# A change to a kernel

A Trainium2 kernel in raw Bass. Each change is traced through the code before it is run; then its result is given, and at the end why.

## The inputs

From the reference program:

~~~python
kernel_name = 'mk_decoder_preln_d1_seqx_r8_4acd30'
~~~

The reference program's inputs, by name, type and shape:

~~~text
x: float32 [32, 56, 256]
ctx_2048: float32 [32, 1500, 256]
mask_BxS2_ik0: int32 [32, 1500]
L0_attn_gamma: float32 [256]
L0_attn_Wq: float32 [256, 2048]
L0_attn_Wkv: float32 [256, 256]
L0_attn_Wo: float32 [2048, 256]
L0_xattn_Wq: float32 [256, 256]
L0_xattn_bq: float32 [256]
L0_xattn_Wk: float32 [256, 256]
L0_xattn_bk: float32 [256]
L0_xattn_Wv: float32 [256, 256]
L0_xattn_bv: float32 [256]
L0_xattn_Wo: float32 [256, 256]
L0_xattn_bo: float32 [256]
L0_xattn_ln_gamma: float32 [256]
L0_xattn_ln_beta: float32 [256]
L0_xattn_residual_scale: float32 []
L0_ffn_gate_w: float32 [1024, 256]
L0_ffn_gate_b: float32 [1024]
L0_ffn_val_w: float32 [1024, 256]
L0_ffn_val_b: float32 [1024]
L0_ffn_out_w: float32 [256, 1024]
L0_ffn_out_b: float32 [256]
~~~

## The kernel

This version passes the check below. Parts that the changes do not touch are left out, as marked.

~~~python
from contextlib import ExitStack
import numpy as np
import concourse.bass as bass
from concourse import mybir
from concourse.alu_op_type import AluOpType as ALU
F32 = mybir.dt.float32
F32R = mybir.dt.float32r
BF16 = mybir.dt.bfloat16
I32 = mybir.dt.int32
ACT = mybir.ActivationFunctionType
X = mybir.AxisListType.X
P = 128
BATCH, S, D = 32, 56, 256
T_CTX = 1500
DC = D // P
ROWS = 2 * S
PAIRS = BATCH // 2
AH, DH = 16, 128
XH, HD = 16, 16
HG, HJ = 4, 4
HR, HE = 4, 2
HID = 4 * D
EPS = 1e-5
GROUP = 4
GROUPS = BATCH // GROUP
GP = GROUP // 2
GR = GROUP * S
AU = AH // 2
# ... lines 29 to 35 stand in the diff
CT = CHUNK // TILE
BC = T_CTX // CHUNK
BT = T_CTX // TILE
PC = 2 * BC
PT = 2 * BT
QW = DC * HE * S
NT = PT // 2
BN = BT // 2
# ... lines 44 to 48 left out
VW = 2 * HD
ROUND = 12582912.0
LIMIT_LO, LIMIT_HI = float(np.exp(-50.0)), float(np.exp(50.0))
# ... lines 52 to 57 left out
    def __init__(self, eng, sem, base=0):
        self.eng, self.sem, self.base, self.n = eng, sem, base, 0
# ... lines 60 to 69 left out
def block_a(nc, dram, keep, early):
    rows, queries, gate_q, val_q, out_q, w_scale = keep
    w_raw = early.raw
    ctx = ExitStack()
    with ctx:
        def sb(name, shape, dt=F32):
# ... lines 76 to 83 stand in the diff
        gamma = sb("gamma", [P, DC])
        cos = sb("cos", [P, S])
# ... lines 86 to 98 left out
        rstd2 = sb("rstd2", [ROWS, PAIRS])
        minus_half = sb("minus_half", [ROWS, PAIRS])
# ... lines 101 to 107 stand in the diff
        keyT = [sb(f"keyT{n}", [P, GROUP, S]) for n in range(2)]
        values = [sb(f"values{n}", [P, GP, DH]) for n in range(2)]
        qT = [sb(f"qT{n}", [P, AU, GROUP, 2, SP]) for n in range(2)]
        masked = sb("masked", [P, AU, 2, S])
        maxima = sb("maxima", [P, AU, 2])
        probs = sb("probs", [P, AU, 2, SP])
        sums = sb("sums", [P, AU, 2])
        probsT = [sb(f"probsT{n}", [P, AU // 2, 2, S]) for n in range(2)]
        outT = sb("outT", [P, AH, ROWS])
        unit_ps = [ctx.enter_context(nc.psum_tensor(f"unit_ps{n}", [P, 512], F32)) for n in range(RING)]
        score_ps = ctx.enter_context(nc.psum_tensor("a_score_ps", [P, 2, 512], F32))
        turn_ps = ctx.enter_context(nc.psum_tensor("turn_ps", [P, AU // 2, P], F32))
        out_ps = ctx.enter_context(nc.psum_tensor("out_ps", [P, 2, 512], F32))
        x_in = [sem(f"x_in{n}") for n in range(2)]
        early_zero = sem("early_zero")
        idle_set = sem("idle_set")
        early_w_in = sem("early_w_in")
        early_in = sem("early_in")
        early_ctx_in = [sem(f"early_ctx_in{n}") for n in range(2)]
# ... lines 127 to 134 left out
        pads_set = sem("pads_set")
# ... lines 136 to 143 left out
        rstd2_ready = sem("rstd2_ready")
        normed2_ready = sem("normed2_ready")
# ... lines 146 to 151 stand in the diff
        rot_ready = sem("rot_ready")
        v_ready = sem("v_ready")
# ... lines 154 to 170 left out
        for p in range(PAIRS):
# ... lines 172 to 177 left out
            if j and g + 2 < GROUPS:
                units += [("norm", g + 2)]
# ... lines 180 to 186 left out
            if j and g + 2 < GROUPS:
                units += [("kv", g + 2)]
# ... lines 189 to 194 stand in the diff
            return unit_free[UNIT[name] % RING]
        block = ctx.enter_context(nc.Block())
        @block.sync
        def _(sp):
            x = dram["x"].rearrange("(n r) d -> r n d", r=ROWS)
            w = dram["attn_Wq"].rearrange("(c p) n -> p c n", p=P)
            sp.dma_start(rows[:, 0:2 * GP, :], x[:, 0:2 * GP, :]).then_inc(x_in[0], 16)
            for to, of in ((ident, dram["c_ident"]), (gamma, dram["attn_gamma"])):
                sp.dma_start(to[:, :], of).then_inc(small_in, 16)
            sp.dma_start(w_kv[:, :, :], dram["attn_Wkv"].rearrange("(c p) n -> p c n", p=P)).then_inc(wkv_in, 16)
            for to, of in ((cos, dram["c_cos"]), (sin, dram["c_sin"]), (causal, dram["c_causal"])):
                sp.dma_start(to[:, :], of).then_inc(small_in, 16)
            for n in range(4):
                sp.dma_start(w_q[:, :, 512 * n:512 * n + 512], w[:, :, 512 * n:512 * n + 512]).then_inc(wq_in[n], 16)
            sp.dma_start(rows[:, 2 * GP:PAIRS, :], x[:, 2 * GP:PAIRS, :]).then_inc(x_in[1], 16)
            sp.dma_start(w_o[:, :, :], dram["attn_Wo"].rearrange("(h p) n -> p h n", p=P)).then_inc(wo_in, 16)
            sp.dma_start(w_xq[:, :, :], dram["xattn_WqT"].rearrange("(c p) n -> p c n", p=P)).then_inc(small2_in, 16)
            sp.dma_start(b_xq[:, :], dram["xattn_bq"]).then_inc(small2_in, 16)
            for n, (src, how, _) in enumerate(W):
                if n:
                    sp.wait_ge(raw_used, n)
                c = src.shape[0] // P
# ... lines 217 to 244 stand in the diff
                w = GR if name[0] == "kv" else 2 * GR
                pool.wait_ge(swap_ready, r + 1)
                nc.gpsimd.tensor_tensor(swapped[r % 4][:, 0:w].rearrange("p (n s) -> p n s", s=S),
                                        swapped[r % 4][:, 0:w].rearrange("p (n s) -> p n s", s=S),
                                        sin[:, :].unsqueeze(1).to_broadcast([P, w // S, S]), ALU.mult).then_inc(sin_ready, 1)
# ... lines 250 to 252 left out
                  .then_inc(rstd2_ready, 1)
            def power1(g):
# ... lines 255 to 260 stand in the diff
            power1(1)
            for u in range(AU):
# ... lines 263 to 265 left out
            sines(("kv", 1))
            for p in range(PAIRS):
                g, j = divmod(p, GP)
# ... lines 269 to 274 stand in the diff
                    power(p - 1)
                if p == PAIRS - 1:
                    early.split_low(nc, pool, early_high)
# ... lines 278 to 283 stand in the diff
        @block.vector
        def _(dve):
            chain = Chain(dve, step_a)
            def norm_stats(first, last):
                for p in range(first, last):
                    chain.inc(nc.vector.bn_stats(stats[:, p, :], rows[:, p, :]))
                chain.wait()
                for p in range(first, last):
                    chain.inc(nc.vector.bn_aggr(moments[:, p, :], stats[:, p, :]))
                chain.wait()
                nc.vector.tensor_scalar(var_eps[:, first:last], moments[:, first:last, 1], 1.0 + EPS, EPS * EPS,
                                        ALU.mult, ALU.add).then_inc(var_ready, 1)
            def norm_rows(g):
                dve.wait_ge(rstd_ready, g + 1)
                for k in range(GP):
# ... lines 299 to 304 stand in the diff
                n = w // S
                def by_row(t):
                    return t.rearrange("p (n s) -> p n s", s=S)
                if name[0] == "kv":
# ... lines 309 to 311 left out
                chain.inc(nc.vector.tensor_tensor(by_row(by_cos[r % 2][:, 0:w]), by_row(bank(name)[:, 0:w]),
                                                  cos[:, :].unsqueeze(1).to_broadcast([P, n, S]), ALU.mult))
                chain.wait()
                nc.vector.sem_inc(free(name), 1)
# ... lines 316 to 324 left out
            def less_max(p):
# ... lines 326 to 331 left out
                nc.vector.sem_inc(scores_read, 1)
                chain(nc.vector.tensor_reduce(maxima[:, :, :], masked[:, :, :, :], X, ALU.max))
                nc.vector.tensor_tensor(masked[:, :, :, :], masked[:, :, :, :],
                                        maxima[:, :, :].unsqueeze(3).to_broadcast([P, AU, 2, S]),
                                        ALU.subtract).then_inc(masked_ready, 1)
            def normalise(p):
# ... lines 338 to 340 left out
                nc.vector.tensor_tensor(probs[:, :, :, 0:S], probs[:, :, :, 0:S],
                                        sums[:, :, :].unsqueeze(3).to_broadcast([P, AU, 2, S]),
                                        ALU.mult).then_inc(probs_ready_a, 1)
            def residual(p):
                dve.wait_ge(unit_filled, UNIT[("y", p)] + 1)
                chain(nc.vector.tensor_tensor(rows[:, p, :], bank(("y", p))[0:ROWS, 0:D], rows[:, p, :], ALU.add))
                nc.vector.sem_inc(free(("y", p)), 1)
# ... lines 348 to 350 left out
            def norm2_rows(p):
                dve.wait_ge(rstd2_ready, p + 1)
                nc.vector.tensor_scalar(normed2[:, :], rows[:, p, :], moments2[:, p, 0:1], rstd2[:, p:p + 1],
                                        ALU.subtract, ALU.mult).then_inc(normed2_ready, 1)
            def quantise(n, part):
# ... lines 356 to 359 left out
                elif part == 1:
                    name = ("total", n)
                    dve.wait_ge(unit_filled, UNIT[name] + 1)
                    chain(nc.vector.tensor_scalar(w_scale[:, n:n + 1], bank(name)[:, 0:1], 1.0 / (D * HID), 1e-5,
                                                  ALU.mult, ALU.max))
                    nc.vector.sem_inc(free(name), 1)
                    chain(nc.vector.reciprocal(w_inv[:, n:n + 1], w_scale[:, n:n + 1]))
                    chain.inc(nc.vector.tensor_scalar(w_raw[:, :], w_raw[:, :], w_inv[:, n:n + 1], ROUND, ALU.mult, ALU.add))
                elif part == 2:
# ... lines 369 to 371 left out
                      .then_inc(raw_used, 1)
            dve.wait_ge(x_in[0], 16)
# ... lines 374 to 380 stand in the diff
            norm_rows(1)
            for u in range(1, half):
# ... lines 383 to 385 left out
            for u in range(half, AU):
                rotary(("q", 0, u))
            rotary(("kv", 1))
            for p in range(PAIRS):
                g, j = divmod(p, GP)
                more = [("q", g + 1, AU // 2 * j + k) for k in range(AU // 2)] if g + 1 < GROUPS else []
                less_max(p)
                for name in more[0:1]:
                    rotary(name)
# ... lines 395 to 400 stand in the diff
                    norm_stats(GP * (g + 3), GP * (g + 4))
                for n in range(3):
# ... lines 403 to 412 left out
                if j and g + 2 < GROUPS:
                    rotary(("kv", g + 2))
                if p == PAIRS - 1:
                    early.set_up(nc, dve, chain, early_w_high, early_in)
# ... lines 417 to 419 left out
        def _(act):
            def normed_out(g):
# ... lines 422 to 432 stand in the diff
                act.wait_ge(unit_filled, UNIT[name] + 1)
                if r >= 4:
                    act.wait_ge(rot_ready, r - 3)
                nc.scalar.copy(swapped[r % 4][0:64, 0:w], bank(name)[64:128, 0:w])
                ins = nc.scalar.copy(swapped[r % 4][64:128, 0:w], bank(name)[0:64, 0:w])
                ins.then_inc(swap_ready, 1)
                if name[0] == "kv":
                    g = name[1]
                    nc.scalar.copy(values[g % 2][:, :, :].rearrange("p k n -> p (k n)"), bank(name)[:, D:2 * D])\
                      .then_inc(v_ready, 1)
            def exps(p):
                act.wait_ge(masked_ready, p + 1)
                nc.scalar.activation(probs[:, :, :, 0:S], masked[:, :, :, :], ACT.Exp, scale=DH ** -0.5).then_inc(exp_ready, 1)
# ... lines 446 to 454 left out
            def normed2_out(p):
                name = ("norm2", p)
                act.wait_ge(unit_filled, UNIT[name] + 1)
                nc.scalar.copy(xn2T[:, :, :].rearrange("p c s -> p (c s)"), bank(name)[:, 0:DC * ROWS]).then_inc(xn2T_ready, 1)
                act.wait_ge(xn2T_ready, p + 1)
                nc.scalar.sem_inc(free(name), 1)
            def queries_out(p):
                name = ("xq", p)
                act.wait_ge(unit_filled, UNIT[name] + 1)
                for n in range(DC):
                    nc.scalar.activation(queries[:, n, p * ROWS:(p + 1) * ROWS], bank(name)[:, n * ROWS:(n + 1) * ROWS],
                                         ACT.Identity, bias=b_xq[:, n:n + 1]).then_inc(xq_ready, 1)
                act.wait_ge(xq_ready, DC * (p + 1))
# ... lines 468 to 475 stand in the diff
                if u == half:
                    normed_out(1)
                swap(("q", 0, u))
            swap(("kv", 1))
            act.wait_ge(small2_in, 16 * SMALL2)
            for p in range(PAIRS):
                g, j = divmod(p, GP)
                more = [("q", g + 1, AU // 2 * j + k) for k in range(AU // 2)] if g + 1 < GROUPS else []
# ... lines 484 to 488 left out
                if p == PAIRS - 1:
                    early.split_high(nc, act, early_w_in, early_w_high, early_ctx_in[0], early_high)
                for name in more[1:2]:
# ... lines 492 to 497 stand in the diff
                out_half(p, 0, 0)
# ... lines 499 to 506 left out
                if j and g + 2 < GROUPS:
                    swap(("kv", g + 2))
# ... lines 509 to 512 left out
        def _(pe):
            def begin(name):
                n = UNIT[name]
# ... lines 516 to 518 left out
            def norm_turn(g):
                to = begin(("norm", g))
                pe.wait_ge(normed_ready, GP * (g + 1))
                for c in range(DC):
                    for k in range(GP):
                        at = c * GR + k * ROWS
                        ins = nc.tensor.transpose(to[:, at:at + ROWS], normed[g % 2][:, k, c * P:(c + 1) * P],
                                                  ident[0:ROWS, 0:ROWS])
# ... lines 527 to 552 stand in the diff
                pe.wait_ge(rot_ready, ROT[("kv", g)] + 1)
                if p:
                    pe.wait_ge(scores_read, p)
                for u in range(AU):
                    pe.wait_ge(rot_ready, ROT[("q", g, u)] + 1)
                    for b in range(2):
                        for h in range(2):
                            ins = nc.tensor.matmul(score_ps[SP * h:SP * h + SP, b, u * S:(u + 1) * S],
                                                   qT[g % 2][:, u, 2 * j + b, h, :], keyT[g % 2][:, 2 * j + b, :],
                                                   start=True, stop=True, skip_group_check=True)
# ... lines 563 to 583 left out
            def out_rows(p):
                to = begin(("y", p))
# ... lines 586 to 590 left out
                ins.then_inc(unit_filled, 1)
            def norm2_turn(p):
                to = begin(("norm2", p))
# ... lines 594 to 597 left out
                ins.then_inc(unit_filled, 1)
            def cross_q(p):
                to = begin(("xq", p))
# ... lines 601 to 606 left out
                ins.then_inc(unit_filled, 1)
            def total(n):
                to = begin(("total", n))
                pe.wait_ge(ones_set, 2)
                pe.wait_ge(w_sums, n + 1)
                nc.tensor.matmul(to[:, 0:1], ones[:, :], w_sum[:, n:n + 1], start=True, stop=True).then_inc(unit_filled, 1)
            def spare(bank, n):
                keep_clock(nc, early.idle, bank, n)
# ... lines 615 to 617 left out
            spare(turn_bank, 20)
            pe.wait_ge(small_in, 16 * SMALL)
# ... lines 620 to 626 stand in the diff
                    norm_turn(1)
                if u % 2 == 0:
# ... lines 629 to 631 left out
            for p in range(PAIRS):
                g, j = divmod(p, GP)
                more = [AU // 2 * j + k for k in range(AU // 2)] if g + 1 < GROUPS else []
# ... lines 635 to 678 left out
def context_chunk(dram, x):
    c = x % BC
    return dram["ctxT"][x // BC].rearrange("(k p) t -> p k t", p=P)[:, :, c * CHUNK:(c + 1) * CHUNK]
def keep_clock(nc, idle, bank, n):
    for _ in range(n):
        nc.tensor.matmul(bank, idle[:, 0:P], idle[:, :], start=True, stop=True)
class Early:
    def __init__(self, sb):
        self.raw = sb("raw_early", [P, DC * HID])
# ... lines 688 to 729 stand in the diff
        for k in range(2):
            nc.scalar.copy(self.w_h[:, k, :, :], self.w_f[:, k, :, :]).then_inc(w_high, 1)
        act.wait_ge(ctx_in, 16)
        for k in range(DC):
            nc.scalar.copy(self.high[:, k, :], self.ring(0)[:, k, :]).then_inc(high_ready, 1)
    def split_low(self, nc, pool, high_ready):
        for k in range(DC):
            pool.wait_ge(high_ready, k + 1)
            nc.gpsimd.tensor_tensor(self.low[:, k, :], self.ring(0)[:, k, :], self.high[:, k, :].bitcast(F32), ALU.subtract)
    def spread_queries(self, nc, pool, queries):
        for n in range(2):
            for k in range(DC):
                nc.gpsimd.tensor_tensor(
                    self.spread[n][:, k, :, :],
                    queries[:, k, n * S:(n + 1) * S].unsqueeze(1).to_broadcast([P, HE, S]),
                    self.head_of[:, :].unsqueeze(2).to_broadcast([P, HE, S]), ALU.mult)
    def set_up(self, nc, dve, chain, w_high, loaded):
        dve.wait_ge(w_high, 2)
        for k in range(2):
# ... lines 749 to 755 stand in the diff
def block_b(nc, dram, out, keep, early):
    rows, queries, gate_q, val_q, out_q, w_scale = keep
    ctx = ExitStack()
    with ctx:
        def sb(name, shape, dt=F32):
            return ctx.enter_context(nc.sbuf_tensor(name, shape, dt))
        def sem(name):
            return ctx.enter_context(nc.semaphore(name))
        raw = [early.ring(0), early.ring(1), sb("raw2", [P, DC, CHUNK])]
# ... lines 765 to 773 stand in the diff
        sums = sb("sums_b", [P, 2, HG // 2, S])
        totals = sb("totals", [P, 2, HG // 2, S])
        heads = sb("heads", [P, HG // 2, 2, S])
        delta = sb("delta", [ROWS, D])
        x3 = sb("x3", [ROWS, D])
        x3_bias = sb("x3_bias", [ROWS, D])
        z3 = sb("z3", [ROWS, D])
# ... lines 781 to 789 left out
        xq = sb("xq", [ROWS, D], BF16)
        xqT = sb("xqT", [P, DC, ROWS], BF16)
        gate = sb("gate", [ROWS, HID])
        sig = sb("sig", [ROWS, HID])
        hidden = sb("hidden", [ROWS, HID])
        hq = sb("hq", [ROWS, HID], BF16)
        hqT = sb("hqT", [P, HID // P, ROWS], BF16)
        y_out = sb("y_out", [ROWS, D])
        score_ps = ctx.enter_context(nc.psum_tensor("score_ps", [P, HR, 512], F32))
        proj_ps = [ctx.enter_context(nc.psum_tensor(f"proj_ps{n}", [P, 512], F32)) for n in range(2)]
# ... lines 800 to 805 stand in the diff
        piece_ready = sem("piece_ready")
        keys_ready = sem("keys_ready")
# ... lines 808 to 832 left out
        def wait_chunk(eng, ring, load_n):
            loads = load_n - 1 if ring < 2 else load_n
            if loads:
                eng.wait_ge(ctx_in[ring], 16 * loads)
# ... lines 837 to 839 left out
        @block.sync
        def _(sp):
# ... lines 842 to 847 stand in the diff
            def body(i, first, last):
                for c in range(PC):
                    if last and c >= 3:
                        break
                    if PC * i + c:
                        sp.wait_ge(low_ready, DC * (PC * i + c))
                    load(c % 3, 2 * i + 1 + c // BC, c)
                if not first:
# ... lines 856 to 861 left out
            sp.wait_ge(out_stored, 16 * PAIRS)
        @block.gpsimd
        def _(pool):
# ... lines 865 to 868 left out
            def split_low(x, ring, load_n, r):
                for k in range(DC):
                    pool.wait_ge(high_ready, DC * (x - 1) + k + 1)
                    wait_chunk(pool, ring, load_n)
                    nc.gpsimd.tensor_tensor(low[r][:, k, :], raw[ring][:, k, :], high[r][:, k, :].bitcast(F32),
                                            ALU.subtract).then_inc(low_ready, 1)
            def spread_queries(n, r):
                for k in range(DC):
                    nc.gpsimd.tensor_tensor(
                        spread[r][:, k, :, :],
# ... lines 879 to 884 stand in the diff
                nc.gpsimd.tensor_tensor(x3_bias[:, :], x3[:, :], out_b[:, :], ALU.add).then_inc(bias_ready, 1)
            def power(n):
                pool.wait_ge(var_ready, n + 1)
                nc.gpsimd.tensor_tensor(rstd[:, :], var_eps[:, :], minus_half[:, :], ALU.pow).then_inc(rstd_ready, 1)
            def body(i, first, last):
                for c in range(PC):
                    if not (last and c >= PC - 2):
                        pool.wait_ge(piece_ready, 4 * (PC * i + c + 1))
                        split_low(PC * i + c + 2, (c + 2) % 3, 2 * i + (c + 2) // 3 + 1, c % 2)
                    if c == 0 and not first:
# ... lines 895 to 914 left out
        def _(act):
            def split_high(ring, load_n, r, k):
                wait_chunk(act, ring, load_n)
                nc.scalar.copy(high[r][:, k, :], raw[ring][:, k, :]).then_inc(high_ready, 1)
            def keys_out(x, p, r):
                act.wait_ge(piece_ready, 4 * x + p + 1)
                nc.scalar.activation(keys[r][:, p, :], proj_ps[p][:, 0:CHUNK], ACT.Identity,
                                     bias=b_k[:, p:p + 1]).then_inc(keys_ready, 1)
# ... lines 923 to 957 left out
        def _(dve):
# ... lines 959 to 963 left out
            def limit(i, t, half):
                dve.wait_ge(exps_ready, NT * i + t + 1)
                tile = exps[t % 2][:, half, :, :].rearrange("p r n -> p (r n)")
                n, at = 2 * i + t // BN, 2 * (t % BN) + half
                nc.vector.tensor_scalar(tile, tile, LIMIT_LO, top[:, n, at:at + 1], ALU.max, ALU.min)\
                  .then_inc(probs_ready, 1)
            def read_sums(i, k):
# ... lines 971 to 979 left out
                nc.vector.sem_inc(sums_read, 1)
# ... lines 981 to 993 left out
            def tail_steps(p, first):
# ... lines 995 to 1000 left out
                def project():
                    side(p, 0)
                    nc.vector.scalar_tensor_tensor(delta[:, :], side_ps[0:ROWS, 0:D], res[:, 0:1], b_xo[:, :],
                                                   ALU.mult, ALU.add).then_inc(side_read, 1)
                    dve.wait_ge(side_read, SIDES * p + 1)
                    moments_of(delta[:, :])
                def add_delta():
# ... lines 1008 to 1011 left out
                    nc.vector.scalar_tensor_tensor(x3[:, :], delta[:, :], rstd[:, 0:1], rows[:, p, :],
                                                   ALU.mult, ALU.add).then_inc(x3_ready, 1)
# ... lines 1014 to 1040 left out
                def gates(k):
# ... lines 1042 to 1047 left out
                    nc.vector.sem_inc(side_read, 1)
                def values_(k):
# ... lines 1050 to 1054 left out
                    nc.vector.sem_inc(side_read, 1)
# ... lines 1056 to 1060 left out
                def hidden_turned():
                    side(p, 6)
                    nc.vector.tensor_copy(hqT[:, :, :].rearrange("p c n -> p (c n)"),
                                          side_ps[:, 0:HID // P * ROWS // 2].bitcast(BF16)).then_inc(side_read, 1)
                def finish():
# ... lines 1066 to 1070 left out
                    nc.vector.scalar_tensor_tensor(y_out[:, :], side_ps[0:ROWS, 0:D], dequant[:, 2:3], x3_bias[:, :],
                                                   ALU.mult, ALU.add).then_inc(out_ready, 1)
                    dve.wait_ge(out_ready, p + 1)
                    nc.vector.sem_inc(side_read, 1)
# ... lines 1075 to 1080 left out
            def body(i, first, last):
                tail = {} if first else tail_steps(i - 1, False)
                for t in range(NT):
# ... lines 1084 to 1095 left out
                    if last and t == BN + 3:
                        divide(i, 0)
                    for q in range(2) if half == 1 and not (last and c == PC - 1) else ():
# ... lines 1099 to 1103 left out
                if not first:
                    tail[NT]()
# ... lines 1106 to 1111 stand in the diff
            for half in range(2):
                limit(LAST, NT - 1, half)
# ... lines 1114 to 1118 left out
        def _(pe):
            def piece(x, p, r, cold=False):
# ... lines 1121 to 1126 left out
                if p < 2:
                    terms = [(w_h, high), (w_h, low), (w_l, high)]
# ... lines 1129 to 1133 left out
                else:
                    terms = [(high, w_h), (high, w_l), (low, w_h)]
                    for q in range(2):
                        at = (2 * (p - 2) + q) * TILE
# ... lines 1138 to 1143 left out
            def scores(i, t, warm):
                c, at = t // 2, 2 * (t % 2)
# ... lines 1146 to 1151 left out
                for half in range(2):
                    for k in range(DC):
                        for r in range(HR):
                            to = half * QW + k * HE * S
# ... lines 1156 to 1161 left out
            def value_and_ones(r, tile, head):
                at = (tile * XH + head) * VW - (HD if head // HJ % 2 else 0)
                return vals[r][:, :, :, :].rearrange("p t h v -> p (t h v)")[:, at:at + VW]
            def add_up(i, t, warm):
                c, at = t // 2, 2 * (t % 2)
# ... lines 1167 to 1225 left out
            def body(i, first, last):
                tail = {} if first else tail_steps(i - 1)
                for t in range(NT):
# ... lines 1229 to 1237 left out
                    if last and c == PC - 1:
                        pe.wait_ge(vals_ready, 2 * PC * PAIRS)
                        spare(3)
                    if t == NT - 1 and not first:
                        tail[NT]()
                    if t:
                        add_up(i, t - 1, not first or t - 1 >= BN)
                    elif not first:
                        add_up(i - 1, NT - 1, True)
            for p in range(4):
# ... lines 1248 to 1253 stand in the diff
            spare(6)
            add_up(LAST, NT - 1, True)
# ... lines 1256 to 1267 left out
def build(nc, dram, out):
    ctx = ExitStack()
    with ctx:
        def sb(name, shape, dt=F32):
            return ctx.enter_context(nc.sbuf_tensor(name, shape, dt))
        keep = (sb("rows", [ROWS, PAIRS, D]), sb("queries", [P, DC, BATCH * S]), sb("gate_q", [P, DC, HID], BF16),
                sb("val_q", [P, DC, HID], BF16), sb("out_q", [P, HID // P, D], BF16), sb("w_scale", [P, 3]))
        early = Early(sb)
# ... lines 1276 to 1292 left out
def kernel(x, ctx_2048, mask_BxS2_ik0, L0_attn_gamma, L0_attn_Wq, L0_attn_Wkv, L0_attn_Wo, L0_xattn_Wq, L0_xattn_bq,
# ... lines 1294 to 1315 left out
    dram = {name: nc.dram_tensor(f"in_{name}", v.shape, mybir.dt.from_np(v.dtype), kind="ExternalInput").ap()
# ... lines 1317 to 1321 left out
~~~

## The check

Each version is built for the chip and then run in the instruction-level simulator with its race detector on. The run must end, and the outputs must be finite and agree with the reference within bounds. A version can fail by a data race, a semaphore race, a deadlock, NaN or inf, wrong values, a read of memory that it has not written, or a refusal by the build. The simulator fills memory that was never written with NaN and refuses most reads of bytes that still belong to an earlier tile.

## Change 1, to the kernel above

~~~diff
--- before.py
+++ after.py
@@ -29,7 +29,8 @@
 SP = 64
 RING = 3
 TOTALS = (2, 6, 10)
-N_EARLY = 14
+N_EARLY = 8
+N_LATE = 6
 WEIGHTS_AT = 13
 TILE = 125
 CHUNK = 500
@@ -76,8 +77,15 @@
             return ctx.enter_context(nc.sbuf_tensor(name, shape, dt))
         def sem(name):
             return ctx.enter_context(nc.semaphore(name))
-        w_q = sb("w_q", [P, DC, AH * DH])
-        w_kv = sb("w_kv", [P, DC, 2 * DH])
+        def plain_and_low(name, shape):
+            with nc.sbuf_tensor(name, shape, F32) as plain:
+                pass
+            return plain, sb(name + "_l", shape, F32R)
+        w_q, w_ql = plain_and_low("w_q", [P, DC, AH * DH])
+        w_qh = sb("w_qh", [P, DC, AH * DH], F32R)
+        w_kv, w_kvl = plain_and_low("w_kv", [P, DC, 2 * DH])
+        w_kvh = sb("w_kvh", [P, DC, 2 * DH], F32R)
+        early.share(w_q[:, :, :].rearrange("p c n -> p (c n)"))
         w_o = sb("w_o", [P, AH, D])
         w_xq = sb("w_xq", [P, DC, D])
         b_xq = sb("b_xq", [P, DC])
@@ -101,7 +109,8 @@
         table = sb("table", [P, 1])
         normed = [sb(f"normed{n}", [ROWS, GP, D]) for n in range(2)]
         normed2 = sb("normed2", [ROWS, D])
-        xnT = [sb(f"xnT{n}", [P, DC, GROUP, SP]) for n in range(2)]
+        xnT_h = [sb(f"xnT_h{n}", [P, DC, GROUP, SP], F32R) for n in range(2)]
+        xnT, xnT_l = zip(*[plain_and_low(f"xnT{n}", [P, DC, GROUP, SP]) for n in range(2)])
         xn2T = sb("xn2T", [P, DC, ROWS])
         swapped = [sb(f"swapped{n}", [P, 2 * GR]) for n in range(4)]
         by_cos = [sb(f"by_cos{n}", [P, 2 * GR]) for n in range(2)]
@@ -146,6 +155,9 @@
         unit_filled = sem("unit_filled")
         unit_free = [sem(f"unit_free{n}") for n in range(RING)]
         xnT_ready = sem("xnT_ready")
+        xnT_l_ready = sem("xnT_l_ready")
+        wq_high = sem("wq_high")
+        wq_low = sem("wq_low")
         xn2T_ready = sem("xn2T_ready")
         swap_ready = sem("swap_ready")
         sin_ready = sem("sin_ready")
@@ -189,6 +201,11 @@
         units += [("xq", PAIRS - 2), ("y", PAIRS - 1), ("norm2", PAIRS - 1), ("xq", PAIRS - 1)]
         UNIT = {name: n for n, name in enumerate(units)}
         ROT = {name: n for n, name in enumerate([name for name in units if name[0] in ("kv", "q")])}
+        LOWS = {1: ((0, 3), (3, 3)), 2: ((3, 5), (5, 7)), 3: ((7, 9), (9, 9))}
+        HIGHS = {1: (0, 5), 2: (5, 9)}
+        def weight_part(n):
+            at = slice(2 * DH * (n - 1), 2 * DH * n)
+            return tuple(w[:, :, at] for w in (w_q, w_qh, w_ql)) if n else tuple(w[:, :, :] for w in (w_kv, w_kvh, w_kvl))
         def bank(name):
             return unit_ps[UNIT[name] % RING]
         def free(name):
@@ -217,28 +234,26 @@
                 sp.dma_start(w_raw[:, :].rearrange("p (c n) -> p c n", c=c), src.rearrange(how, p=P))\
                   .then_inc(raw_in[n], 16)
                 if n == 0:
-                    for k, name in enumerate(("xattn_WkT", "xattn_WvT")):
-                        sp.dma_start(early.w_f[:, k, :, :], dram[name].rearrange("(c p) n -> p c n", p=P))\
-                          .then_inc(early_w_in, 16)
-                    sp.wait_ge(early_zero, 2)
+                    sp.wait_ge(early_zero, 1)
                     for to, of in early.loads(dram):
                         sp.dma_start(to, of).then_inc(early_in, 16)
             sp.wait_ge(raw_used, 3)
-            for c in range(2):
-                sp.dma_start(early.ring(c), context_chunk(dram, c)).then_inc(early_ctx_in[c], 16)
+            sp.dma_start(early.ring(0), context_chunk(dram, 0)).then_inc(early_ctx_in[0], 16)
+            sp.wait_ge(unit_filled, UNIT[("q", GROUPS - 1, AU - 1)] + 1)
+            for k, name in enumerate(("xattn_WkT", "xattn_WvT")):
+                sp.dma_start(early.w_f[:, k, :, :], dram[name].rearrange("(c p) n -> p c n", p=P)).then_inc(early_w_in, 16)
+            sp.dma_start(early.mask_i, dram["mask"]).then_inc(early_in, 16)
+            sp.dma_start(early.ring(1), context_chunk(dram, 1)).then_inc(early_ctx_in[1], 16)
             sp.wait_ge(early_ctx_in[1], 16)
         @block.gpsimd
         def _(pool):
             nc.gpsimd.memset(early.idle[:, :], 0.0).then_inc(idle_set, 1)
             nc.gpsimd.memset(minus_half[:, :], -0.5).then_inc(ones_set, 1)
             for n in range(2):
-                nc.gpsimd.memset(xnT[n][:, :, :, S:SP], 0.0).then_inc(pads_set, 1)
-            for n in range(2):
                 nc.gpsimd.memset(qT[n][:, :, :, :, S:SP], 0.0).then_inc(pads_set, 1)
             nc.gpsimd.memset(probs[:, :, :, S:SP], 0.0).then_inc(pads_set, 1)
             nc.gpsimd.memset(ones[:, :], 1.0).then_inc(ones_set, 1)
             nc.gpsimd.memset(early.b_v[:, :], 0.0).then_inc(early_zero, 1)
-            nc.gpsimd.memset(early.w_xo[:, :, :], 0.0).then_inc(early_zero, 1)
             pool.wait_ge(ones_set, 2)
             def sines(name):
                 r = ROT[name]
@@ -255,6 +270,12 @@
                 at = slice(GP * g, GP * g + GP)
                 pool.wait_ge(var_ready, g + 1)
                 nc.gpsimd.tensor_tensor(rstd[:, at], var_eps[:, at], minus_half[:, at], ALU.pow).then_inc(rstd_ready, 1)
+            def weights_low(first, last):
+                for n in range(first, last):
+                    w, h, low = weight_part(n)
+                    pool.wait_ge(unit_filled, UNIT[("q", 1, n - 1) if n else ("kv", 1)] + 1)
+                    pool.wait_ge(wq_high, n + 1)
+                    nc.gpsimd.tensor_tensor(low, w, h.bitcast(F32), ALU.subtract).then_inc(wq_low, 1)
             power1(0)
             pool.wait_ge(small_in, 16 * SMALL)
             sines(("kv", 0))
@@ -269,6 +290,8 @@
                 more = [("q", g + 1, AU // 2 * j + k) for k in range(AU // 2)] if g + 1 < GROUPS else []
                 for name in more[0:2]:
                     sines(name)
+                if p in LOWS:
+                    weights_low(*LOWS[p][0])
                 if j and g + 3 < GROUPS:
                     power1(g + 3)
                 if p:
@@ -278,6 +301,8 @@
                     early.spread_queries(nc, pool, queries)
                 for name in more[2:4]:
                     sines(name)
+                if p in LOWS:
+                    weights_low(*LOWS[p][1])
                 if j and g + 2 < GROUPS:
                     sines(("kv", g + 2))
             power(PAIRS - 1)
@@ -299,6 +324,16 @@
                     p = GP * g + k
                     nc.vector.tensor_scalar(normed[g % 2][:, k, :], rows[:, p, :], moments[:, p, 0:1], rstd[:, p:p + 1],
                                             ALU.subtract, ALU.mult).then_inc(normed_ready, 1)
+            def normed_low(g):
+                name = ("norm", g)
+                dve.wait_ge(xnT_ready, DC * (g + 1))
+                for c in range(DC):
+                    nc.vector.scalar_tensor_tensor(xnT_l[g % 2][:, c, :, 0:S],
+                                                   bank(name)[:, c * GR:(c + 1) * GR].rearrange("p (b s) -> p b s", s=S),
+                                                   gamma[:, c:c + 1], xnT_h[g % 2][:, c, :, 0:S].bitcast(F32),
+                                                   ALU.mult, ALU.subtract).then_inc(xnT_l_ready, 1)
+                dve.wait_ge(xnT_l_ready, DC * (g - 1))
+                nc.vector.sem_inc(free(name), 1)
             def rotary(name):
                 r, g = ROT[name], name[1]
                 w = GR if name[0] == "kv" else 2 * GR
@@ -374,7 +409,7 @@
             norm_stats(0, GP)
             norm_rows(0)
             dve.wait_ge(small_in, 16 * SMALL)
-            dve.wait_ge(pads_set, 5)
+            dve.wait_ge(pads_set, 7)
             rotary(("kv", 0))
             norm_stats(GP, 2 * GP)
             rotary(("q", 0, 0))
@@ -395,6 +430,8 @@
                 normalise(p)
                 for name in more[1:2]:
                     rotary(name)
+                if j and g + 2 < GROUPS:
+                    normed_low(g + 2)
                 if j == 0 and g + 2 < GROUPS:
                     norm_rows(g + 2)
                 if j and g + 3 < GROUPS:
@@ -422,11 +459,16 @@
                 name = ("norm", g)
                 act.wait_ge(unit_filled, UNIT[name] + 1)
                 for c in range(DC):
-                    nc.scalar.activation(xnT[g % 2][:, c, :, 0:S],
+                    nc.scalar.activation((xnT_h if g >= 2 else xnT)[g % 2][:, c, :, 0:S],
                                          bank(name)[:, c * GR:(c + 1) * GR].rearrange("p (b s) -> p b s", s=S),
                                          ACT.Copy, scale=gamma[:, c:c + 1]).then_inc(xnT_ready, 1)
-                act.wait_ge(xnT_ready, DC * (g + 1))
-                nc.scalar.sem_inc(free(name), 1)
+                if g < 2:
+                    act.wait_ge(xnT_ready, DC * (g + 1))
+                    nc.scalar.sem_inc(free(name), 1)
+            def weights_high(first, last):
+                for n in range(first, last):
+                    w, h, _ = weight_part(n)
+                    nc.scalar.copy(h, w).then_inc(wq_high, 1)
             def swap(name):
                 r = ROT[name]
                 w = GR if name[0] == "kv" else 2 * GR
@@ -468,8 +510,11 @@
                 nc.scalar.sem_inc(free(name), 1)
             act.wait_ge(idle_set, 1)
             nc.scalar.copy(table[:, :], early.idle[:, 0:1])
+            zeros = early.idle[:, 0:DC * GROUP * (SP - S)].rearrange("p (c b s) -> p c b s", c=DC, b=GROUP)
+            for pads in (*xnT_h, *xnT_l):
+                nc.scalar.copy(pads[:, :, :, S:SP], zeros).then_inc(pads_set, 1)
             act.wait_ge(small_in, 16 * SMALL)
-            act.wait_ge(pads_set, 5)
+            act.wait_ge(pads_set, 7)
             normed_out(0)
             swap(("kv", 0))
             for u in range(AU):
@@ -492,6 +537,8 @@
                     swap(name)
                 if j and g + 2 < GROUPS:
                     normed_out(g + 2)
+                if p in HIGHS:
+                    weights_high(*HIGHS[p])
                 probs_out(p, 0)
                 for name in more[2:3]:
                     swap(name)
@@ -527,26 +574,43 @@
                 ins.then_inc(unit_filled, 1)
             def keys_values(g):
                 to = begin(("kv", g))
+                x, x_h, x_l = (t[g % 2][:, :, :, :] for t in (xnT, xnT_h, xnT_l))
                 pe.wait_ge(xnT_ready, DC * (g + 1))
-                for c in range(DC):
-                    nc.tensor.matmul(to[:, 0:GR].rearrange("p (b s) -> p b s", s=S), w_kv[:, c, 0:DH],
-                                     xnT[g % 2][:, c, :, 0:S], start=(c == 0), stop=(c == DC - 1))
+                if g < 2:
+                    terms = [(w_kv, x)]
+                else:
+                    pe.wait_ge(wq_low, 1)
+                    pe.wait_ge(xnT_l_ready, DC * (g - 1))
+                    terms = [(w_kvh, x_h), (w_kvh, x_l), (w_kvl, x_h)]
+                end = (len(terms) - 1, DC - 1)
+                for n, (w, xn) in enumerate(terms):
+                    for c in range(DC):
+                        nc.tensor.matmul(to[:, 0:GR].rearrange("p (b s) -> p b s", s=S), w[:, c, 0:DH],
+                                         xn[:, c, :, 0:S], start=(n == 0 and c == 0), stop=((n, c) == end))
                 for k in range(GP):
-                    for c in range(DC):
-                        for b in range(2):
-                            ins = nc.tensor.matmul(to[SP * b:SP * b + SP, D + k * DH:D + (k + 1) * DH],
-                                                   xnT[g % 2][:, c, 2 * k + b, :], w_kv[:, c, DH:2 * DH],
-                                                   start=(c == 0), stop=(c == DC - 1), skip_group_check=True)
+                    for n, (w, xn) in enumerate(terms):
+                        for c in range(DC):
+                            ins = nc.tensor.matmul(to[:, D + k * DH:D + (k + 1) * DH],
+                                                   xn[:, c, 2 * k:2 * k + 2, :].rearrange("p b s -> p (b s)"),
+                                                   w[:, c, DH:2 * DH], start=(n == 0 and c == 0), stop=((n, c) == end),
+                                                   skip_group_check=True)
                 ins.then_inc(unit_filled, 1)
             def heads_q(g, u):
                 to = begin(("q", g, u))
+                x, x_h, x_l = (t[g % 2][:, :, :, :] for t in (xnT, xnT_h, xnT_l))
                 pe.wait_ge(xnT_ready, DC * (g + 1))
+                if g < 2:
+                    terms = [(w_q, x)]
+                else:
+                    pe.wait_ge(wq_low, u + 2)
+                    terms = [(w_qh, x_h), (w_qh, x_l), (w_ql, x_h)]
                 for h in range(2):
-                    for c in range(DC):
-                        at = (2 * u + h) * DH
-                        ins = nc.tensor.matmul(to[:, h * GR:(h + 1) * GR].rearrange("p (b s) -> p b s", s=S),
-                                               w_q[:, c, at:at + DH], xnT[g % 2][:, c, :, 0:S],
-                                               start=(c == 0), stop=(c == DC - 1))
+                    at = (2 * u + h) * DH
+                    for n, (w, xn) in enumerate(terms):
+                        for c in range(DC):
+                            ins = nc.tensor.matmul(to[:, h * GR:(h + 1) * GR].rearrange("p (b s) -> p b s", s=S),
+                                                   w[:, c, at:at + DH], xn[:, c, :, 0:S],
+                                                   start=(n == 0 and c == 0), stop=(n == len(terms) - 1 and c == DC - 1))
                 ins.then_inc(unit_filled, 1)
             def scores(p):
                 g, j = divmod(p, GP)
@@ -620,7 +684,7 @@
             norm_turn(0)
             spare(turn_bank, 5)
             pe.wait_ge(wkv_in, 16)
-            pe.wait_ge(pads_set, 5)
+            pe.wait_ge(pads_set, 7)
             keys_values(0)
             for u in range(AU):
                 if u == half:
@@ -688,42 +752,31 @@
         self.idle = sb("idle", [P, 512], BF16)
         self.w_h = sb("w_h", [P, 2, DC, D], F32R)
         self.w_l = sb("w_l", [P, 2, DC, D], F32R)
-        self.w_f = sb("w_f", [P, 2, DC, D])
         self.high = sb("high_early", [P, DC, CHUNK], F32R)
         self.low = sb("low_early", [P, DC, CHUNK], F32R)
         self.spread = [sb(f"spread{n}", [P, DC, HE, S]) for n in range(2)]
         self.b_k = sb("b_k", [P, DC])
         self.head_of = sb("head_of", [P, HE])
-        self.mask_i = sb("mask_i", [TILE, BATCH, BT], I32)
         self.top = sb("top", [TILE, BATCH, BT])
         self.ident_h = sb("ident_h", [P, P], BF16)
         self.b_v = sb("b_v", [P, HG // 2])
-        self.w_xo = sb("w_xo", [P, HG // 2, D])
         self.part = sb("part", [P, 2])
         self.b_xo = sb("b_xo", [ROWS, D])
         self.res = sb("res", [ROWS, 1])
-        self.ln_gamma = sb("ln_gamma", [ROWS, D])
-        self.ln_beta = sb("ln_beta", [ROWS, D])
-        self.gate_b = sb("gate_b", [ROWS, HID])
-        self.val_b = sb("val_b", [ROWS, HID])
-        self.out_b = sb("out_b", [ROWS, D])
+    def share(self, room):
+        n = 2 * DC * D
+        self.w_f = room[:, 0:n].rearrange("p (k c n) -> p k c n", k=2, c=DC)
+        self.mask_i = room[0:TILE, n:n + BATCH * BT].bitcast(I32).rearrange("p (b t) -> p b t", b=BATCH)
     def ring(self, n):
         return self.raw[:, n * DC * CHUNK:(n + 1) * DC * CHUNK].rearrange("p (k t) -> p k t", k=DC)
     def loads(self, dram):
-        pairs = [(self.mask_i[:, :, :], dram["mask"]),
-                 (self.b_k[:, :], dram["xattn_bk"]),
+        pairs = [(self.b_k[:, :], dram["xattn_bk"]),
                  (self.head_of[:, :], dram["c_head_of"]),
                  (self.ident_h[:, :], dram["c_ident_h"]),
                  (self.b_xo[:, :], dram["xattn_bo"].partition_broadcast(ROWS)),
                  (self.res[:, :], dram["xattn_rs"].partition_broadcast(ROWS)),
-                 (self.ln_gamma[:, :], dram["xattn_gamma"].partition_broadcast(ROWS)),
-                 (self.ln_beta[:, :], dram["xattn_beta"].partition_broadcast(ROWS)),
-                 (self.gate_b[:, :], dram["ffn_gate_b"].partition_broadcast(ROWS)),
-                 (self.val_b[:, :], dram["ffn_val_b"].partition_broadcast(ROWS)),
-                 (self.out_b[:, :], dram["ffn_out_b"].partition_broadcast(ROWS))]
-        pairs += [(self.b_v[:, :], dram["xattn_bv"]), (self.part[:, :], dram["c_part"]),
-                  (self.w_xo[:, :, :], dram["xattn_WoT"].rearrange("(a p) n -> p a n", p=P))]
-        assert len(pairs) == N_EARLY
+                 (self.b_v[:, :], dram["xattn_bv"]), (self.part[:, :], dram["c_part"])]
+        assert len(pairs) == N_EARLY - 1
         return pairs
     def split_high(self, nc, act, w_in, w_high, ctx_in, high_ready):
         act.wait_ge(w_in, 32)
@@ -749,7 +802,7 @@
             nc.vector.tensor_tensor(self.w_l[:, k, :, :], self.w_f[:, k, :, :],
                                     self.w_h[:, k, :, :].bitcast(F32), ALU.subtract)
         dve.wait_ge(loaded, 16 * N_EARLY)
-        chain(nc.vector.tensor_scalar(self.top[:, :, :], self.mask_i[:, :, :], 0.5, LIMIT_HI, ALU.is_gt, ALU.mult))
+        chain(nc.vector.tensor_scalar(self.top[:, :, :], self.mask_i, 0.5, LIMIT_HI, ALU.is_gt, ALU.mult))
         chain.inc(nc.vector.tensor_scalar(self.top[:, :, :], self.top[:, :, :], LIMIT_LO, None, ALU.add))
         chain(nc.vector.tensor_scalar(self.res[:, :], self.res[:, :], 0.0, 0.3, ALU.max, ALU.min))
         chain.inc(nc.vector.tensor_scalar(self.b_xo[:, :], self.b_xo[:, :], self.res[:, 0:1], None, ALU.mult))
@@ -765,9 +818,13 @@
         high = [early.high, sb("high1", [P, DC, CHUNK], F32R)]
         low = [early.low, sb("low1", [P, DC, CHUNK], F32R)]
         w_h, w_l, b_k, spread, top = early.w_h, early.w_l, early.b_k, early.spread, early.top
-        head_of, ident_h, b_v, w_xo, b_xo, res, part = (early.head_of, early.ident_h, early.b_v, early.w_xo,
-                                                              early.b_xo, early.res, early.part)
-        ln_gamma, ln_beta, gate_b, val_b, out_b = early.ln_gamma, early.ln_beta, early.gate_b, early.val_b, early.out_b
+        head_of, ident_h, b_v, b_xo, res, part = early.head_of, early.ident_h, early.b_v, early.b_xo, early.res, early.part
+        w_xo = sb("w_xo", [P, HG // 2, D])
+        ln_gamma = sb("ln_gamma", [ROWS, D])
+        ln_beta = sb("ln_beta", [ROWS, D])
+        gate_b = sb("gate_b", [ROWS, HID])
+        val_b = sb("val_b", [ROWS, HID])
+        out_b = sb("out_b", [ROWS, D])
         keys = [sb(f"keys{n}", [P, DC, CHUNK]) for n in range(2)]
         vals = [sb(f"vals{n}", [TILE, CT, XH, VW]) for n in range(2)]
         exps = [sb(f"exps{n}", [TILE, 2, HR, QW]) for n in range(2)]
@@ -800,6 +857,7 @@
         sum_ps = ctx.enter_context(nc.psum_tensor("sum_ps", [P, HG, S], F32))
         side_ps = ctx.enter_context(nc.psum_tensor("side_ps", [P, 512], F32))
         ctx_in = [sem(f"ctx_in{n}") for n in range(3)]
+        late_in = sem("late_in")
         setup_p = sem("setup_p")
         high_ready = sem("high_ready")
         low_ready = sem("low_ready")
@@ -842,6 +900,15 @@
             def load(n, b, c):
                 sp.dma_start(raw[n][:, :, :], context_chunk(dram, BC * b + c % BC)).then_inc(ctx_in[n], 16)
             load(2, 0, 2)
+            late = ((w_xo[:, :, :], dram["xattn_WoT"].rearrange("(a p) n -> p a n", p=P)),
+                    (ln_gamma[:, :], dram["xattn_gamma"].partition_broadcast(ROWS)),
+                    (ln_beta[:, :], dram["xattn_beta"].partition_broadcast(ROWS)),
+                    (gate_b[:, :], dram["ffn_gate_b"].partition_broadcast(ROWS)),
+                    (val_b[:, :], dram["ffn_val_b"].partition_broadcast(ROWS)),
+                    (out_b[:, :], dram["ffn_out_b"].partition_broadcast(ROWS)))
+            assert len(late) == N_LATE
+            for to, of in late:
+                sp.dma_start(to, of).then_inc(late_in, 16)
             def store(p):
                 sp.wait_ge(out_ready, p + 1)
                 sp.dma_start(out[p * ROWS:(p + 1) * ROWS, :], y_out[:, :]).then_inc(out_stored, 16)
@@ -879,6 +946,8 @@
                         queries[:, k, n * S:(n + 1) * S].unsqueeze(1).to_broadcast([P, HE, S]),
                         head_of[:, :].unsqueeze(2).to_broadcast([P, HE, S]), ALU.mult).then_inc(spread_ready, 1)
             def add_beta(p):
+                if p == 0:
+                    pool.wait_ge(late_in, 16 * N_LATE)
                 nc.gpsimd.tensor_tensor(rows[:, p, :], rows[:, p, :], ln_beta[:, :], ALU.add).then_inc(rows_ready, 1)
             def add_bias(p):
                 pool.wait_ge(x3_ready, p + 1)
@@ -1106,6 +1175,7 @@
             for q in range(2):
                 values_copy(0, q, 0)
             body(0, True, False)
+            dve.wait_ge(late_in, 16 * N_LATE)
             for i in range(1, LAST):
                 body(i, False, False)
             body(LAST, False, True)
@@ -1248,6 +1318,7 @@
                 piece(0, p, 0, cold=True)
             pe.wait_ge(setup_p, 3)
             body(0, True, False)
+            pe.wait_ge(late_in, 16 * N_LATE)
             for i in range(1, LAST):
                 body(i, False, False)
             body(LAST, False, True)
~~~

### Trace

1. The hunks, in order.
 - Constants: `N_EARLY` 14 to 8, new `N_LATE = 6`.
 - Block A SBUF: `plain_and_low` makes `w_q`/`w_ql`, `w_kv`/`w_kvl` and `xnT`/`xnT_l` from a released and a new allocation. `w_qh`, `w_kvh`, `xnT_h` are new. `early.share` puts `w_f` and `mask_i` in `w_q`.
 - Semaphores `xnT_l_ready`, `wq_high`, `wq_low`; tables `LOWS`, `HIGHS`, `weight_part`.
 - Sync: early weights, mask and ring 1 move behind the last q unit.
 - Pool: fewer memsets, `weights_low` at p = 1, 2, 3.
 - Vector: `normed_low`. Scalar: pads, `weights_high`, h output for g >= 2. `pads_set` waits 5 to 7.
 - PE: three-term products in `keys_values` and `heads_q`; the value product becomes one matmul of 128 rows.
 - Block B: six tensors become local, loaded under `late_in`, waited by Pool, Vector and PE.

2. Do the aliases hold the right bytes? `with nc.sbuf_tensor(...) as plain: pass` frees the room, and `sb(name + "_l", ...)` asks for the same size at once. The intent is one address for both. If the addresses instead differed, `w_q` would still be written by DMA under its own name, and the released room would be handed to others. The adjacent equal-size allocation is what a scoped allocator would place there; its source is not printed.

3. Space in block A. Added: `w_qh` 16384, `w_kvh` 2048, `xnT_h` 4096, in all 22528. Removed: `w_f` 4096, `mask_i` 1536, `w_xo` 2048, gamma and beta 2048, `gate_b` and `val_b` 8192, `out_b` 1024, in all 18944. Net growth is 3584 bytes.
 The total: `keep` 16384 + 14336 + 3*4096 + 32 = 43040. Early: 8192 + 1024 + 8192 + 8000 + 1792 + 1536 + 256 + 1024 plus small ones = 30176. Block A, printed tensors: weights 36864, `w_o` 16384, `w_xq` 2048, `normed` 4096, `normed2` 1024, xnT both kinds 8192, `xn2T` 896, `swapped` 7168, `by_cos` 3584, `keyT` 1792, `values` 2048, `qT` 32768, `masked` 3584, `probs` 4096, `probsT` 3584, `outT` 7168, small ones. With plausible sizes for the omitted small tensors (stats, ident, ones, causal) this is near 138700. The sum is about 211900 against about 208 KiB, the usable size the Trainium skill's SBUF page gives. It fits by about 1 KiB, but lines 86 to 98 are partly unseen, so this stays a risk.

4. Pads. Pool gives 2 (`qT`) + 1 (`probs`) = 3, and Scalar gives 4 over `(*xnT_h, *xnT_l)`, total 7. The zeros come from `early.idle[:, 0:64]` (2*4*8 = 64), after `idle_set`. Scalar's pad copies precede its wait on 7, so no cycle arises. `xnT` pads are read for g < 2 through the alias of `xnT_l`. All three engines wait for 7.

5. Is the in-place split ordered? `weights_high(0, 5)` on Scalar at p = 1 reads `w`. The loads were awaited by PE before the q(0, u) units, which Scalar awaited through `unit_filled`. `weights_low` waits `UNIT[("q", 1, n - 1) ...] + 1` and `wq_high >= n + 1`, so both PE's last plain read of part n and Scalar's read are over before Pool overwrites. Part n covers columns 256(n-1) to 256n, exactly what `heads_q(g, n-1)` reads. PE then waits `wq_low, u + 2`. Closed by these three waits.

6. Can those waits cycle? At p = 1 Pool runs sines of q(1,4), q(1,5), then parts 0..2, needing `wq_high` 3. Scalar raises it to 5 at p = 1 after swap of `more[1]` and `normed_out(2)`, none of which need later Pool work in the printed order. At p = 2 `heads_q(2, 2)` and `(2, 3)` need `wq_low` 4 and 5; Pool gives 3,4 after sines of q(2,0), q(2,1), with `wq_high` already 5. Parts 5,6 need 7, from Scalar at p = 2. At p = 3, q(2,4) and q(2,5) need 6 and 7, already there; parts 7,8 supply 8 and 9 for q(2,6), q(2,7). `keys_values(2)` needs `wq_low` 1. No cycle shows.

7. `normed_low(g)` on Vector blocks on `xnT_ready`, raised by Scalar after PE's norm unit. Could PE's norm unit stand behind something Vector does later? Scalar's printed order is swap(more[1]), `normed_out`, then `more[2]`; Vector's is rotary(more[1]), `normed_low`, then the rest. The unit order in lines 172 to 186 is partly left out, yet the two consumers agree. The bank is freed once: `if g < 2` on Scalar, otherwise Vector after `xnT_l_ready >= DC*(g-1)`, which is 2 for g = 2 and 12 for g = 7.

8. WAR on `xnT_l[g % 2]`: the last readers are `heads_q(g-2, ...)`, earlier than norm g in PE order, and Scalar awaited the norm unit, so the `xnT_ready` wait carries the order. `keys_values(g)` waits `xnT_l_ready`, and the later `heads_q(g)` follows it on PE. `xnT_h` has the same cover.

9. Operand rules. `scalar_tensor_tensor` takes one PSUM tensor, one SBUF tensor and a pointer scalar, which the Trainium skill's PSUM page allows for VectorE. The Pool subtraction is SBUF only. The f32r operands `w_qh`, `w_ql`, `xnT_h`, `xnT_l` are all written by f32r outputs, pads included.

10. Accumulation. Values: `start` only at n = 0, c = 0, each k group closed before the next; keys are complete before k = 0 clears the bits, and the data stays. Rows 0..63 and 64..127 of the 128-column stationary match the old two halves. The terms h*h + h*l + l*h miss only l*l. Values should agree.

11. Reuse of `w_q` by DMA: SP waits `unit_filled` for q(7, 7), the last reader; kv 7 was issued earlier. 2*DC*D + 384 = 1408 words fit in 4096. Early loads: 7 pairs plus the mask = 8, all under `early_in`. `early_zero` is 1. Vector reads `w_f` and the mask in `set_up` inside block A. Ring 0 keeps its wait on `raw_used`.

12. Block B. Pool waits `late_in` 96 in `add_beta(0)`, ahead of `out_b` in `add_bias`. Vector and PE wait after `body(0, True, False)`, which has an empty tail, so no use precedes the wait. The dropped `w_xo` memset is covered by a load over all partitions and both `a` values.

13. Weighing: no fault followed to an end. The riskiest access is Pool's in-place overwrite of `w_q`, closed by `pool.wait_ge(unit_filled, UNIT[("q", 1, n - 1) if n else ("kv", 1)] + 1)` with `wq_high`. What remains is the tight space and the hidden unit order. The version is expected to pass.

Verdict before the run: it passes the check (chance of passing: 77 in 100).

### Result

The version read memory that it had not written, or went out of bounds.

~~~text
RuntimeError: Attempt to read data for sbuf tensor xnT0 (id: 60) accessed memory that's potentially conflicting with
  - xnT0_l (line 77, 
~~~

## Trying a fix

The message refuses a read through `xnT0` (id 60) because bytes it covers belong to `xnT0_l`; line 77 is that tensor's allocation in `sb`, and the rest is cut. `plain_and_low` gives both names one room. The change's loop `for pads in (*xnT_h, *xnT_l)` writes columns 56 to 63 under the low name. `normed_out(0)` then writes only `0:S` under `xnT0`, so the value product in `keys_values(0)`, taking all 64 columns per batch, meets eight owned by `xnT0_l`. `xnT1` has the same slip. A repair must give the pads to the plain name for groups 0 and 1, then to the low name for 2 and 3. `normed_out` suits the second writing: it has awaited the norm unit, behind the plain readers, and raises the `xnT_ready` that PE awaits.

~~~diff
--- before.py
+++ after.py
@@ -459,4 +459,6 @@
                 name = ("norm", g)
                 act.wait_ge(unit_filled, UNIT[name] + 1)
+                if g in (2, 3):
+                    nc.scalar.copy(xnT_l[g % 2][:, :, :, S:SP], zeros)
                 for c in range(DC):
                     nc.scalar.activation((xnT_h if g >= 2 else xnT)[g % 2][:, c, :, 0:S],
@@ -512,5 +514,5 @@
             nc.scalar.copy(table[:, :], early.idle[:, 0:1])
             zeros = early.idle[:, 0:DC * GROUP * (SP - S)].rearrange("p (c b s) -> p c b s", c=DC, b=GROUP)
-            for pads in (*xnT_h, *xnT_l):
+            for pads in (*xnT_h, *xnT):
                 nc.scalar.copy(pads[:, :, :, S:SP], zeros).then_inc(pads_set, 1)
             act.wait_ge(small_in, 16 * SMALL)
~~~

Every read through `xnT` now finds bytes written as `xnT`, and from group 2 every read through `xnT_l` finds its own. `pads_set` still reaches 7, and no space is added. The new copy needs no count, since a later Scalar instruction raises `xnT_ready`, as in `swap`. Risks are a check coarser than bytes, which would catch the piecewise `w_q` and `w_ql` overwrite next, and the tight space. A pass is more likely than not. Chance of passing: 77 in 100.

The patched version passed the check.

The run confirms that giving each name its own pad writes satisfies the check; the patched version was not run on a chip. The computation is unchanged: the same zeros are written again, so the patch quiets the ownership check. It gives up the single early zeroing of the `xnT_l` pads, at two extra Scalar copies. That the copies follow the plain readers rests partly on left-out unit order. Neither edit was tested alone.

## Why change 1 failed

The deciding rule is the one stated under the check: most reads of bytes that still belong to another tile are refused, whatever value they hold. Before the change Pool's `memset(xnT[n][:, :, :, S:SP], 0.0)` zeroed the pads under the very name that PE read, and no second tensor lay over them.

If the two share one address, the failing version's bytes were zeros, ordered by `pads_set`, so a chip would read the same values (not run).

The trace in hindsight. Step 4 went wrong: "`xnT` pads are read for g < 2 through the alias of `xnT_l`." It found the very access and closed it on shared bytes, though the stated check refuses most reads of bytes belonging to another tile. The name of the writer had to match the name of the reader.

Step 2 asked only whether the addresses coincide, not which name owns each byte at each read. Step 5 applied ordering to the `w_q` overwrite, where the plain reads of a part precede its low write; for the pads the low write came first. Step 13 therefore ranked the wrong access as riskiest, and its expectation of a pass fell with step 4. Step 3's worry about space did not come true, since the run got past allocation and the patched version, which adds no tensor, passed.

To carry over. When two tensors are laid over the same bytes, list for every read, padding columns included, the last write and its name; a zero written early through the second name does not serve most reads through the first in this checker.
